# A change to a kernel

A Trainium2 kernel in raw Bass. Each change is traced through the code before it is run; then its result is given, and at the end why.

## The inputs

From the reference program:

~~~python
kernel_name = 'mk_flamingo_gated_d4_seqx_r8_05b618'
~~~

The reference program's inputs, by name, type and shape:

~~~text
x: float32 [8, 128, 128]
ctx_1024: float32 [8, 77, 128]
mask_BxSxS2_ik0: int32 [8, 128, 77]
mask_BxS2_if1: int32 [8, 77]
g_xattn: float32 [4]
g_ffn: float32 [4]
L0_xattn_Wq: float32 [128, 1024]
L0_xattn_Wk: float32 [128, 1024]
L0_xattn_Wv: float32 [128, 1024]
L0_xattn_Wo: float32 [1024, 128]
L0_ffn_w_router: float32 [8, 128]
L0_ffn_w_gate: float32 [256, 128]
L0_ffn_w_down: float32 [8, 128, 256]
L1_xattn_w_kv: float32 [128, 2048]
L1_xattn_w_q: float32 [128, 1024]
L1_xattn_w_out1: float32 [1024, 128]
L1_xattn_w_out2: float32 [128, 128]
L1_xattn_gamma: float32 [128]
L1_ffn_Wg: float32 [128, 8]
L1_ffn_bg: float32 [8]
L1_ffn_W1: float32 [8, 128, 256]
L1_ffn_b1: float32 [8, 256]
L1_ffn_W2: float32 [8, 256, 128]
L1_ffn_b2: float32 [8, 128]
L2_xattn_w_sim: float32 [384]
L2_xattn_b_sim: float32 [1]
L2_xattn_W_qv: float32 [512, 128]
L2_xattn_b_qv: float32 [128]
L2_ffn_gate_w: float32 [8, 128]
L2_ffn_gate_b: float32 [8]
L2_ffn_w1: float32 [8, 128, 512]
L2_ffn_b1: float32 [8, 512]
L2_ffn_w2: float32 [8, 512, 128]
L2_ffn_b2: float32 [8, 128]
L3_xattn_Wq: float32 [128, 128]
L3_xattn_Wk: float32 [128, 128]
L3_xattn_Wv: float32 [128, 128]
L3_xattn_Wo: float32 [128, 128]
L3_ffn_Wr: float32 [128, 8]
L3_ffn_br: float32 [8]
L3_ffn_ln_g: float32 [128]
L3_ffn_ln_b: float32 [128]
L3_ffn_W1: float32 [8, 128, 512]
L3_ffn_b1: float32 [8, 512]
L3_ffn_W2: float32 [8, 512, 128]
L3_ffn_b2: float32 [8, 128]
~~~

## The kernel

This version passes the check below. Parts that the changes do not touch are left out, as marked.

~~~python
from contextlib import ExitStack
import concourse.bass as bass
from concourse import mybir
F32 = mybir.dt.float32
F32R = mybir.dt.float32r
I32 = mybir.dt.int32
ALU = mybir.AluOpType
ACT = mybir.ActivationFunctionType
AX_X = mybir.AxisListType.X
B = 8
S = 128
D = 128
K = 77
H = 16
G = 4
NG = H // G
E = 8
# ... lines 18 to 23 stand in the diff
    def __init__(self, eng, sem):
        self.eng, self.sem, self.n = eng, sem, 0
# ... lines 26 to 35 left out
        self.fills, self.dh, self.scale, self.masked = fills, dh, scale, masked
        self.wide = dh == 64
# ... lines 38 to 51 left out
        for tick in range(NG):
# ... lines 53 to 63 left out
        return None if slot[0] in "XN" else self.BANK[slot[0]][slot[1] % len(self.BANK[slot[0]])]
# ... lines 65 to 67 left out
        base = self.start[bank] + self.first[bank]
        if isinstance(step, int):
            return base + sum(self.bank(s) == bank and self.there(s, e) for e in range(step) for s in self.slots)
        one = self.before(bank, 1)
        return (step - 1) * self.each[bank] + one
    def use(self, kind, n, b):
        slot = next(s for s in self.slots if s[:2] == (kind, n))
        step, bank = b + slot[2], self.bank(slot)
        if isinstance(step, int) and step < 0:
            return bank, self.start[bank] + sum(self.bank(("F", f)) == bank for f in range(n))
        earlier = [s for s in self.slots[:self.slots.index(slot)] if self.bank(s) == bank and self.there(s, step)]
        return bank, self.before(bank, step) + len(earlier)
# ... lines 80 to 88 left out
SHARED = 0
def build(nc, A, out):
    ctx = ExitStack()
    with ctx:
        def sb(name, shape, dt=F32):
            return ctx.enter_context(nc.sbuf_tensor(name, shape, dt))
        sems = {}
        def sem(name):
            if name not in sems:
                sems[name] = ctx.enter_context(nc.semaphore(name))
            return sems[name]
        P = [ctx.enter_context(nc.psum_tensor(f"bank{i}", [128, 512], F32)) for i in range(8)]
        x = sb("x", [S, B, D])
        xn = sb("xn", [S, B, D])
        xnT = sb("xnT", [D, B, S])
        cx = sb("cx", [K, B, D])
        cxT = sb("cxT", [D, B, K])
        ident = sb("ident", [128, 128])
        ones = sb("ones", [128, 128])
        upper = sb("upper", [128, 128])
        gates = sb("gates", [128, 8])
        tg = sb("tg", [128, 8])
        exponent = sb("exponent", [128, 8])
        stats = [sb(f"stats{i}", [128, B, 6]) for i in range(2)]
        mv = [sb(f"mv{i}", [128, B, 2]) for i in range(2)]
# ... lines 114 to 120 stand in the diff
        for n in ("L1o2", "L3q", "L3k", "L3v"):
# ... lines 122 to 138 left out
        va = [sb(f"va{j}", [K, H * 64]) for j in range(2)]
        va8 = [sb(f"va8{j}", [K, H, 32]) for j in range(2)]
        cb = [sb(f"cb{j}", [D, K]) for j in range(2)]
        k3 = sb("k3", [128, K])
        rope = [sb(f"rope{j}", [128, 2, 4, S]) for j in range(2)]
        sc = sb("sc", [S, NG, G, K])
        pr = sb("pr", [S, NG, G, K])
        pT = [sb(f"pT{g}", [K, G, S]) for g in range(NG)]
        mx = sb("mx", [S, NG, G])
        total = sb("total", [S, NG, G])
        rc = sb("rc", [S, NG, G])
        oT = [sb(f"oT{j}", [128, 8, S]) for j in range(2)]
        zT = sb("zT", [D, S])
# ... lines 152 to 163 stand in the diff
        tokens_high = sb("tokens_high", [D, B, S], F32R)
        tokens_low = sb("tokens_low", [D, B, S], F32R)
        w1_high = [sb(f"w1_high{j}", [D, 512], F32R) for j in range(2)]
        w1_low = [sb(f"w1_low{j}", [D, 512], F32R) for j in range(2)]
        lng = sb("lng", [D, 2])
        small = {n: sb(f"r_{n}", [128, B, E]) for n in
# ... lines 170 to 175 stand in the diff
        attended_context = qT[1]
# ... lines 177 to 186 left out
        filled = [sem(f"filled{i}") for i in range(8)]
        taken = [sem(f"taken{i}") for i in range(8)]
        uses, count, attn, ffn = {}, [0] * 8, {}, {}
        def plan_use(key, bank):
            uses[key] = (bank, count[bank])
            count[bank] += 1
        for b in range(B):
            plan_use(("cx", b), b)
        for n in range(4):
# ... lines 196 to 209 left out
            else:
                attn[n] = Attention(PROJECTIONS[n], 8 if n == 3 else 64, 8.0 ** -0.5 if n == 3 else 64.0 ** -0.5,
                                    n != 1, n == 1, SPREAD[n], count)
# ... lines 213 to 222 stand in the diff
                plan_use(("combT", n, 0), 6)
# ... lines 224 to 240 left out
        def out_use(n, i, q):
            after_b2 = isinstance(i, int) and n != SHARED
            return 4 + q % 2, 2 * i + (ffn[n][4 + q % 2] + q // 2 + after_b2)
        def fill(pe, use):
            if positive(use[1]):
                pe.wait_ge(taken[use[0]], use[1])
            return P[use[0]]
        def read(eng, use):
            eng.wait_ge(filled[use[0]], use[1] + 1)
            return P[use[0]]
        def after(eng, use):
            eng.wait_ge(taken[use[0]], use[1] + 1)
        block = ctx.enter_context(nc.Block())
        loads = {}
        def loaded(eng, group):
            eng.wait_ge(sem("ld_" + group), loads[group])
# ... lines 257 to 261 left out
        def want(group, dst, src):
            plan.append((group, dst, src))
            loads[group] = loads.get(group, 0) + 16
        for c_ in range(2):
# ... lines 266 to 297 left out
        for i in range(G):
            want("w3", w["L3o"][32 * i:32 * i + 8, :].rearrange("d (g n) -> d g n", g=NG),
                 A["L3_xattn_Wo"].rearrange("(g i d) n -> i d g n", g=NG, i=G)[i])
# ... lines 301 to 309 stand in the diff
        late_plan = [(w["L1q"][:, :], A["L1_xattn_w_q"]),
# ... lines 311 to 316 left out
        def _(sp):
            for group, dst, src in plan:
# ... lines 319 to 325 stand in the diff
                            if name == "w1":
                                sp.wait_ge(sem(f"w1_split{n}"), 2 * i + (j - 1))
                            elif name == "b1":
                                after(sp, hidden_use(n, i - 1, 2 * j + 1, HIDDEN_BLOCKS[n] - 1))
                            else:
                                sp.wait_ge(filled[5], 2 * i + (ffn[n][5] + j - 1))
# ... lines 332 to 342 stand in the diff
            return int(st in ("y1", "i3"))
        def norm_begin(v, c, st, lo, hi, src):
            o = own(st)
            for t in range(lo, hi):
                last = v.bn_stats(stats[o][:, t, :], src[:, t, :])
            c(last)
            for t in range(lo, hi):
                last = v.bn_aggr(mv[o][:, t, :], stats[o][:, t, :])
            c(last)
            v.tensor_scalar(ve[o][:, lo:hi], mv[o][:, lo:hi, 1], EPS, None, ALU.add).then_inc(sem(f"var_{st}"), hi - lo)
# ... lines 353 to 366 left out
        def norm_half(v, c, st, c_, src, dst):
            norm_begin(v, c, st, 4 * c_, 4 * c_ + 4, src)
            norm_end(v, st, 4 * c_, 4 * c_ + 4, src, dst)
# ... lines 370 to 384 left out
        def between_vector(v, c, n, place):
            norms = between_stages(n)
# ... lines 387 to 392 stand in the diff
                        c(v.scalar_tensor_tensor(yb[:, t, :], yb[:, t, :], mv[1][:, t, 0:1], gamma[:, :], ALU.subtract, ALU.mult))
# ... lines 394 to 421 stand in the diff
# ... lines 422 to 429 left out
        def turn_tensor(pe, st, c_, src):
            use = uses["turn", st, c_]
            bank = fill(pe, use)
            for t in range(4):
                pe.wait_ge(sem(f"out_{st}"), 4 * c_ + t + 1)
                last = nc.tensor.transpose(bank[:, t * S:(t + 1) * S], src[:, 4 * c_ + t, :], ident[:, :])
            last.then_inc(filled[use[0]], 1)
        def turn_scalar(a, st, c_, dst):
# ... lines 438 to 466 stand in the diff
            def step(s, parity):
# ... lines 468 to 488 left out
        def mha_tensor(pe, n):
# ... lines 490 to 528 left out
            def work(kind, g, b, j):
                if kind not in "XN":
# ... lines 531 to 558 left out
                    elif kind == "T":
                        pe.wait_ge(sem(f"weights{n}"), NG * b + (g + 1))
                        for i in range(G):
# ... lines 562 to 571 stand in the diff
                            last = nc.tensor.matmul(bank[32 * i:32 * i + 32, 0:S], va8[j][:, G * g + i, :], pT[g][:, i, :],
# ... lines 573 to 583 left out
                    last.then_inc(filled[use[0]], 1)
            def extra(s, tick):
                if (s, tick) == (1, NG - 1):
                    after(pe, uses["turn", f"a{n}", 1])
# ... lines 588 to 594 stand in the diff
                loaded(pe, "late")
# ... lines 596 to 604 left out
        def mha_vector(v, c, n):
# ... lines 606 to 641 left out
            def work(kind, g, b, j):
# ... lines 643 to 678 left out
                elif kind != "X":
                    use = m.use(kind, g, b)
                    if kind == "Y":
                        bank = read(v, use)
# ... lines 683 to 695 stand in the diff
                    c(v.tensor_scalar(bias0[:, :, :], maskI[:, :, :], 0, NEG, ALU.is_equal, ALU.mult))
                    v.wait_ge(sem("tg"), 1)
# ... lines 698 to 701 left out
        def mha_scalar(a, n):
# ... lines 703 to 724 left out
            def work(kind, g, b, j):
# ... lines 726 to 737 left out
                elif kind != "N":
                    use = m.use(kind, g, b)
                    if kind == "T":
                        bank = read(a, use)
                        nc.scalar.activation(pT[g][:, :, :], bank[0:K, :].rearrange("p (h t) -> p h t", h=G), ACT.Copy)\
# ... lines 743 to 753 stand in the diff
                    if kind == "Z":
                        bank = read(a, use)
                        nc.scalar.activation(zT[:, :], bank[:, 0:S], ACT.Relu).then_inc(taken[use[0]], 1)
# ... lines 757 to 923 left out
        def ffn_loop(eng, unit, biases=None):
# ... lines 925 to 931 left out
        def ffn_tensor(pe, n):
            blocks = HIDDEN_BLOCKS[n]
            width = 128 * blocks
            def hidden(i, q):
                j, c_ = part(i, q)
                if n != SHARED and (j, q) in ((0, 0), (1, 1), (1, 2)):
                    pe.wait_ge(sem(f"w1_split{n}"), 2 * i + (j + 1))
                if n != SHARED and isinstance(i, int) and i == 0:
                    pe.wait_ge(sem(f"tokens_split{n}"), 1)
                for nb in range(blocks):
                    use = hidden_use(n, i, q, nb)
                    bank = fill(pe, use)
                    block, half = slice(nb * 128, (nb + 1) * 128), slice(4 * c_, 4 * c_ + 4)
                    if n == SHARED:
                        last = nc.tensor.matmul(bank[:, :], wg[:, block], xnT[:, half, :], start=True, stop=True)
                    else:
                        nc.tensor.matmul(bank[:, :], w1_high[j][:, block], tokens_high[:, half, :], start=True, stop=False)
                        nc.tensor.matmul(bank[:, :], w1_high[j][:, block], tokens_low[:, half, :], start=False, stop=False)
                        last = nc.tensor.matmul(bank[:, :], w1_low[j][:, block], tokens_high[:, half, :], start=False, stop=True)
                    last.then_inc(filled[use[0]], 1)
            def outputs(i, q):
                j, c_ = part(i, q)
                h = hT[c_ if n == SHARED else q % 2]
                offset = 0 if n == SHARED else width
                if (j, q) in ((0, 0), (1, 1), (1, 2)):
                    pe.wait_ge(sem(f"ld_w2_{n}{j}"), 16 * i + 16)
                use = out_use(n, i, q)
                bank = fill(pe, use)
                for t in range(4):
                    for nb in range(blocks):
                        if n == SHARED:
                            if t == 0:
                                after(pe, hidden_use(n, 0, c_, nb))
                        elif t == 0:
                            after(pe, hidden_use(n, i, q, nb))
                        last = nc.tensor.matmul(bank[:, t * D:(t + 1) * D], h[:, nb, t * S:(t + 1) * S],
                                                we[n][j][:, offset + nb * D:offset + (nb + 1) * D],
                                                start=nb == 0, stop=nb == blocks - 1)
                last.then_inc(filled[use[0]], 1)
# ... lines 971 to 977 left out
            if n == 2:
                turn_first_half(pe, n)
# ... lines 980 to 989 stand in the diff
            if n == SHARED:
                hidden(0, 1)
                pe.wait_ge(sem("chosen"), 1)
# ... lines 993 to 1001 left out
            def biases():
# ... lines 1003 to 1005 left out
                        pe.wait_ge(sem("combined"), n + 1)
                    for t in range(4):
                        last = nc.tensor.transpose(bank[0:E, t * S:(t + 1) * S], small["cb"][:, 4 * c_ + t, :], ident[:, :])
                    last.then_inc(filled[6 + c_], 1)
                for c_ in range(2):
# ... lines 1011 to 1015 left out
                    last.then_inc(filled[4 + c_], 1)
# ... lines 1017 to 1023 stand in the diff
                    bank = read(a, use)
                    if n == SHARED:
                        nc.scalar.activation(hT[q % 2][:, nb, :], bank[:, :], func).then_inc(taken[use[0]], 1)
                    else:
                        j, at = part(i, q)[0], 2 * 128 * blocks + nb
                        if nb == 0 and (j, q) in ((0, 0), (1, 1), (1, 2)):
                            a.wait_ge(sem(f"ld_b1_{n}{j}"), 16 * i + 16)
                        nc.scalar.activation(hT[q % 2][:, nb, :], bank[:, :], func, bias=we[n][j][:, at:at + 1])\
                          .then_inc(taken[use[0]], 1)
            def unit(i, q):
                if q < 3:
                    hidden(i, q + 1)
                elif not isinstance(i, int):
# ... lines 1037 to 1045 stand in the diff
            else:
                def biases():
# ... lines 1048 to 1052 left out
        def ffn_vector(v, c, n):
            s3 = small
            def wide(tile):
                return tile[:, :].unsqueeze(2).to_broadcast([128, B, E])
            def first_largest(values, largest, chosen):
                c(v.tensor_tensor(s3["eq"][:, :, :], values[:, :, :], wide(largest), ALU.is_equal))
                c(v.tensor_tensor(s3["eq"][:, :, :], s3["eq"][:, :, :], s3["pri"][:, :, :], ALU.mult))
                c(v.tensor_reduce(col["km"][:, :], s3["eq"][:, :, :], AX_X, ALU.max))
                c(v.tensor_tensor(chosen[:, :, :], s3["eq"][:, :, :], wide(col["km"]), ALU.is_equal))
# ... lines 1062 to 1065 left out
                v.tensor_copy(s3["L"][:, :, :], logits).then_inc(taken[6], 1)
            else:
                v.tensor_tensor(s3["L"][:, :, :], logits, br[n][:, :].unsqueeze(1).to_broadcast([128, B, E]), ALU.add)\
                 .then_inc(taken[6], 1)
            after(v, use)
            c(v.tensor_reduce(col["m1"][:, :], s3["L"][:, :, :], AX_X, ALU.max))
# ... lines 1072 to 1084 stand in the diff
                v.tensor_tensor(s3["m"][:, :, :], s3["one1"][:, :, :], s3["one2"][:, :, :], ALU.add).then_inc(sem("chosen"), 1)
                v.wait_ge(sem("chosen"), n + 1)
                if n == SHARED:
                    c(v.tensor_tensor(s3["ex"][:, :, :], s3["ex"][:, :, :], wide(col["rz"]), ALU.mult))
                c(v.tensor_tensor(s3["ex"][:, :, :], s3["ex"][:, :, :], s3["m"][:, :, :], ALU.mult))
# ... lines 1090 to 1092 left out
                    v.scalar_tensor_tensor(s3["ex"][:, :, :], rank, CAPACITY + 0.5, s3["ex"][:, :, :], ALU.is_lt, ALU.mult)\
# ... lines 1094 to 1099 left out
                c(v.tensor_scalar(col["km"][:, :], col["km"][:, :], tg[:, 4 + n:5 + n], None, ALU.mult))
                v.tensor_tensor(s3["cb"][:, :, :], s3["ex"][:, :, :], wide(col["km"]), ALU.mult).then_inc(sem("combined"), 1)
            v.wait_ge(sem("combined"), n + 1)
            def unit(i, q):
# ... lines 1104 to 1113 left out
                for t in range(4):
                    tile = 4 * c_ + t
                    last = v.scalar_tensor_tensor(x[:, tile, :], bank[:, t * D:(t + 1) * D],
                                                  s3["cb"][:, tile, bass.ds(2 * i + j, 1)], x[:, tile, :], ALU.mult, ALU.add)
# ... lines 1118 to 1125 stand in the diff
                    bank = read(v, use)
                    v.wait_ge(taken[use[0]], use[1])
                    xs = x[:, 4 * c_:4 * c_ + 4, :]
                    v.tensor_tensor(xs, xs, bank[:, :].rearrange("p (t d) -> p t d", t=4), ALU.add).then_inc(taken[4 + c_], 1)
                if n == 1:
                    loaded(v, "w2")
                    v.tensor_scalar(c3[:, :, :], cxT[:, :, :], wsim[:, 2:3], wsim[:, 0:1], ALU.mult, ALU.add).then_inc(sem("c3"), 1)
                    v.tensor_scalar(c2[:, :, :], cxT[:, :, :], wsim[:, 1:2], None, ALU.mult).then_inc(sem("c3"), 1)
                if n == 2:
                    loaded(v, "w3")
# ... lines 1136 to 1141 stand in the diff
            g.memset(ident[:, :], 0.0).then_inc(sem("identity"), 1)
            g.memset(exponent[:, :], -0.5).then_inc(sem("identity"), 1)
            g.wait_ge(sem("identity"), 2)
            g.affine_select(out=ident[:, :], in_=ident[:, :], compare_op=ALU.not_equal, fill=1.0, base=0,
                            pattern=[[-1, 128]], channel_multiplier=1).then_inc(sem("identity"), 1)
# ... lines 1147 to 1169 left out
            g.affine_select(out=headmask[:, :], in_=headmask[:, :], compare_op=ALU.is_ge, fill=0.0, base=7,
                            pattern=[[8, H]], channel_multiplier=-1).then_inc(done, 1)
            g.wait_ge(done, 10 + E)
            g.wait_ge(sem("cleared"), 3)
# ... lines 1174 to 1191 stand in the diff
        CONSTANTS = 10 + E
        @block.tensor
        def _(pe):
# ... lines 1195 to 1199 left out
            for n in range(4):
                turn_tensor(pe, f"a{n}", 0, xn)
                if n == 2:
# ... lines 1203 to 1209 stand in the diff
            nc.scalar.activation(tg[:, :], gates[:, :], ACT.Tanh).then_inc(sem("tg"), 1)
# ... lines 1211 to 1213 left out
            for n in range(4):
# ... lines 1215 to 1220 left out
                if n == 0:
                    after(a, attn[0].use("Y", 0, B - 1))
                    for dst, src in late_plan:
# ... lines 1224 to 1231 stand in the diff
            for c_ in range(2):
# ... lines 1233 to 1235 left out
            for n in range(4):
# ... lines 1237 to 1239 left out
                if n == 2:
# ... lines 1241 to 1247 stand in the diff
    from concourse.bass_utils import run_bass_kernel_spmd as _run
# ... lines 1249 to 1283 left out
~~~

## The check

Each version is built for the chip and then run in the instruction-level simulator with its race detector on. The run must end, and the outputs must be finite and agree with the reference within bounds. A version can fail by a data race, a semaphore race, a deadlock, NaN or inf, wrong values, a read of memory that it has not written, or a refusal by the build. The simulator fills memory that was never written with NaN and refuses most reads of bytes that still belong to an earlier tile. The race detector takes semaphore waits and drains, with what follows from them, as order. Queue order serves between TensorE's matmuls and transposes, except in the row-tile case below; on another engine it does not order a compute instruction's write after an earlier compute instruction's read, whatever the distance. It also counts as data races, when nothing orders them, two engines on one PSUM bank and 32-partition quadrant, reads included; two matmuls from different row tiles of one tiling mode into one bank and quadrant; and two Pool instructions in which different Q7 cores both read or both write the same 16 partitions, the cores being counted from each operand's start partition. A wait on an engine's compute instruction covers its earlier compute instructions. Most reads of SBUF or PSUM bytes last written under another tensor's name are refused, padding included.

## Change 1, to the kernel above

~~~diff
--- before.py
+++ after.py
@@ -18,6 +18,11 @@
 HALF = 4 * S
 UNITS = 2 * E
 CAPACITY = 160
+TILES = B * S // 128 + E - 1
+REGION = B * S
+ROWS = E * REGION + 128
+CARGO = 2 * D + 2
+NOWHERE = 1.0e6
 NEG = -1.0e30
 EPS = 1e-5
 class Chain:
@@ -114,7 +119,10 @@
         ve = [sb(f"ve{i}", [128, B]) for i in range(2)]
         rstd = [sb(f"rstd{i}", [128, B]) for i in range(2)]
         w = {}
-        for n in ("L0q", "L0qs", "L0k", "L0ks", "L0v", "L0o"):
+        wide_weights = sb("wide_weights", [D, 4, H * 64])
+        for i, n in enumerate(("L0q", "L0k", "L0v", "L0o")):
+            w[n] = wide_weights[:, i, :]
+        for n in ("L0qs", "L0ks"):
             w[n] = sb(n, [D, H * 64])
         for n in "qkvo":
             w["L1" + n] = w["L0" + n]
@@ -152,12 +160,12 @@
         yb = sb("yb", [S, B, D])
         wr = {n: sb(f"wr{n}", [D, E]) for n in range(4)}
         br = {n: sb(f"br{n}", [128, E]) for n in (1, 2, 3)}
-        b2 = {n: sb(f"b2{n}", [E, D]) for n in (1, 2, 3)}
+        b2 = {n: sb(f"b2{n}", [E, D]) for n in (1, 2)}
         wg = sb("wg", [D, 2 * 128])
         row = {n: 2 * 128 * HIDDEN_BLOCKS[n] + HIDDEN_BLOCKS[n] if n else 2 * D for n in range(4)}
-        we = {n: [sb(f"we{n}{j}", [128, row[n]]) for j in range(2)] for n in range(4)}
+        we = {n: [sb(f"we{n}{j}", [128, row[n]]) for j in range(2)] for n in range(3)}
         EXPERT_PARTS = {0: {"w2": slice(0, row[0])}}
-        for n in (1, 2, 3):
+        for n in (1, 2):
             m = 128 * HIDDEN_BLOCKS[n]
             EXPERT_PARTS[n] = {"w1": slice(0, m), "b1": slice(2 * m, 2 * m + HIDDEN_BLOCKS[n]), "w2": slice(m, 2 * m)}
         hT = [sb(f"hT{j}", [128, 4, HALF]) for j in range(2)]
@@ -170,6 +178,28 @@
                  ("L", "L2", "ex", "eq", "one1", "one2", "pri", "cb", "m")}
         col = {n: sb(f"c_{n}", [128, B]) for n in ("m1", "m2", "z", "rz", "km", "s")}
         combT = sb("combT", [E, B, S])
+        cargo = sb("cargo", [S, B, CARGO])
+        arrived = cargo[:, :, D:2 * D]
+        counted = {n: sb(f"n_{n}", [128] + shape) for n, shape in
+                   (("base", [1, E]), ("thr", [E, 8]), ("tri", [E, E]), ("slot", [TILES, E]))}
+        integers = sb("integers", [128, TILES, E], I32)
+        route3 = {n: sb(f"t_{n}", [128] + shape) for n, shape in
+                  (("sum", [1, E]), ("over", [E, 8]), ("tiles", [E]), ("before", [E, E]), ("upto", [E]), ("past", [TILES, E]),
+                   ("cut", [TILES, E]), ("expert", [TILES]), ("gone", [TILES]), ("row", [TILES]), ("pos", [B, E]))}
+        position = sb("position", [128, B], I32)
+        table = sb("table", [128, 2 * TILES], I32)
+        far = sb("far", [128, ROWS // 128])
+        tile_b1 = sb("tile_b1", [128, 4, 4])
+        tile_row = sb("tile_row", [128, TILES], I32)
+        tile_w1 = [hT[0][:, k, :] for k in range(4)]
+        tile_hidden = [hT[1][:, k, :].rearrange("p (n t) -> p n t", n=4) for k in range(2)]
+        tile_in = [rope[0][:, :, :, :].rearrange("p a n t -> p (a n t)")[:, CARGO * k:CARGO * (k + 1)] for k in range(3)]
+        tile_xT = [rope[1][:, 0, k, :] for k in range(2)]
+        tile_sum = [rope[1][:, 0, 2 + k, :] for k in range(2)]
+        tile_out = [rope[1][:, 1, k, :] for k in range(3)]
+        tile_w2 = wide_weights[:, :, :].rearrange("p a (b f) -> p (a b) f", b=2)
+        tile_b2 = w["L0qs"][:, :].rearrange("p (e d) -> p e d", e=E)
+        sent = nc.dram_tensor("sent", (ROWS, CARGO), F32, kind="Internal").ap()
         c3 = sc[:, 0:2, :, :].rearrange("p a b k -> p (a b) k")
         c2 = sc[:, 2:4, :, :].rearrange("p a b k -> p (a b) k")
         aT = pT
@@ -213,10 +243,16 @@
                 count[:] = attn[n].end()
             for c_ in range(2):
                 plan_use(("turn", f"f{n}", c_), 6 + c_)
-            plan_use(("logits", n), 6)
             if n == 3:
                 for c_ in range(2):
-                    plan_use(("turn", "i3", c_), 4 + c_)
+                    plan_use(("logits", n, c_), 4 + c_)
+                    plan_use(("rank", n, c_), 6 + c_)
+                for i in range(TILES):
+                    plan_use(("tile_in", i), i % 2)
+                    plan_use(("tile_hidden", i), 2 + i % 2)
+                    plan_use(("tile_out", i), 4 + i % 2)
+                continue
+            plan_use(("logits", n), 6)
             if n == SHARED:
                 plan_use("rank", 7)
             else:
@@ -301,9 +337,8 @@
         want("w3", validI[:, :, :], A["mask_BxS2_if1"].rearrange("(a b) k -> a b k", a=1).to_broadcast([128, B, K]))
         want("f3", wr[3][:, :], A["L3_ffn_Wr"])
         want("f3", br[3][:, :], all_rows(A["L3_ffn_br"], E))
-        want("f3", b2[3][:, :], A["L3_ffn_b2"])
         want("f3", lng[:, :], A["L3_ffn_ln"])
-        for n in (1, 2, 3):
+        for n in (1, 2):
             for j in range(2):
                 for name, columns in EXPERT_PARTS[n].items():
                     want(f"{name}_{n}{j}", we[n][j][:, columns], A[f"L{n}_experts"][j][:, columns])
@@ -319,7 +354,16 @@
                 if group == "w3":
                     sp.wait_ge(sem("cleared"), 3)
                 sp.dma_start(dst, src).then_inc(sem("ld_" + group), 16)
-            for n in range(4):
+            for n in range(3):
+                if n == 1:
+                    sp.wait_ge(sem("far"), 1)
+                    sp.dma_start(sent.rearrange("(p j) c -> p j c", p=128)[:, :, CARGO - 1:CARGO], far[:, :].unsqueeze(2),
+                                 allow_slow_non_contiguous=True).then_inc(sem("unsent"), 16)
+                if n == 2:
+                    after(sp, attn[1].use("Y", 0, B - 1))
+                    sp.dma_start(tile_w2, A["L3_experts"][:, :, 512:1024].rearrange("e p f -> p e f")).then_inc(sem("ld_tile_w2"), 16)
+                    sp.dma_start(tile_b2, A["L3_ffn_b2"].rearrange("(a e) d -> a e d", a=1).to_broadcast([128, E, D]))\
+                      .then_inc(sem("ld_tile_b2"), 16)
                 with sp.Fori(1, E // 2) as i:
                     for j in range(2):
                         for name, columns in EXPERT_PARTS[n].items():
@@ -332,11 +376,30 @@
                             sp.dma_start(we[n][j][:, columns],
                                          A[f"L{n}_experts"][bass.ds(2 * i + j, 1), :, columns].rearrange("a p f -> (a p) f"))\
                               .then_inc(sem(f"ld_{name}_{n}{j}"), 16)
-            for c_ in range(2):
-                after(sp, out_use(3, E // 2 - 1, 2 * c_ + 1))
-                sp.dma_start(out[4 * c_:4 * c_ + 4].rearrange("b t d -> t b d"), x[:, 4 * c_:4 * c_ + 4, :])\
-                  .then_inc(sem("stored"), 16)
-            sp.wait_ge(sem("stored"), 32)
+            sp.wait_ge(sem("table"), 1)
+            expert = [sp.value_load(table[0:1, TILES + i:TILES + i + 1], min_val=0, max_val=E - 1) for i in range(TILES)]
+            start = [sp.value_load(table[0:1, i:i + 1], min_val=0, max_val=ROWS - 128) for i in range(TILES)]
+            def fetch_weights(i):
+                if i >= 4:
+                    after(sp, uses["tile_hidden", i - 4])
+                source = A["L3_experts"][bass.ds(expert[i], 1), :, :].rearrange("a p f -> (a p) f")
+                sp.dma_start(tile_w1[i % 4], source[:, 0:512]).then_inc(sem(f"ld_tile_w1{i % 4}"), 16)
+                sp.dma_start(tile_b1[:, i % 4, :], source[:, 1024:1028]).then_inc(sem(f"ld_tile_w1{i % 4}"), 16)
+            def fetch_tokens(i):
+                if i >= 3:
+                    sp.wait_ge(sem("tile_done"), i - 2)
+                sp.dma_start(tile_in[i % 3], sent[bass.ds(start[i], 128), :]).then_inc(sem(f"ld_tile_in{i % 3}"), 16)
+            for i in range(4):
+                fetch_weights(i)
+            sp.wait_ge(sem("sent"), 16 * B)
+            for i in range(3):
+                fetch_tokens(i)
+            for i in range(3, TILES):
+                if i + 1 < TILES:
+                    fetch_weights(i + 1)
+                fetch_tokens(i)
+            for k in range(3):
+                sp.wait_ge(sem(f"stored{k}"), 16 * ((TILES - k + 2) // 3))
         def one(tile, b):
             return tile[:, bass.ds(b, 1), :].rearrange("p a n -> p (a n)")
         def own(st):
@@ -387,6 +450,8 @@
             for where, stage, t in between_order(n):
                 if where != place:
                     continue
+                if n == 3 and (stage, t) == (1, B - 1):
+                    locate(v, c, 0)
                 if stage:
                     st = norms[stage - 1]
                     if st == "y1":
@@ -394,28 +459,27 @@
                         v.wait_ge(sem("rstd_y1"), t + 1)
                         c(v.scalar_tensor_tensor(x[:, t, :], yb[:, t, :], rstd[1][:, t:t + 1], x[:, t, :], ALU.mult, ALU.add))
                     else:
-                        src, dst = (xn, yb) if st == "i3" else (x, xn)
+                        src, dst = (xn, cargo[:, :, 0:D]) if st == "i3" else (arrived if n == 3 else x, xn)
                         norm_end(v, st, t, t + 1, src, dst)
                 if stage < len(norms):
                     st = norms[stage]
                     if st == "i3":
                         v.wait_ge(sem("out_f3"), t + 1)
-                    norm_begin(v, c, st, t, t + 1, {"y1": yb, "i3": xn}.get(st, x))
+                    norm_begin(v, c, st, t, t + 1, {"y1": yb, "i3": xn, "f3": arrived}.get(st, x))
         def between_pool(g, n):
             norms = between_stages(n)
             for _, stage, t in between_order(n):
-                if n != SHARED and (stage, t) == (0, B - 1):
+                if n in (1, 2) and (stage, t) == (0, B - 1):
                     split_tokens(g, n, 0)
                 if stage < len(norms):
                     norm_root(g, norms[stage], t, t + 1)
-            if n != SHARED:
+            if n in (1, 2):
                 split_tokens(g, n, 1)
         def split_tokens(g, n, c_):
-            src = attended_context if n == 3 else xnT
             g.wait_ge(*rooted[-1])
-            after(g, uses["turn", "i3" if n == 3 else f"f{n}", c_])
+            after(g, uses["turn", f"f{n}", c_])
             half = slice(4 * c_, 4 * c_ + 4)
-            g.tensor_tensor(tokens_low[:, half, :], src[:, half, :], tokens_high[:, half, :], ALU.subtract)\
+            g.tensor_tensor(tokens_low[:, half, :], xnT[:, half, :], tokens_high[:, half, :], ALU.subtract)\
              .then_inc(sem(f"tokens_split{n}"), 1)
         def split_expert(g, n, i, j):
             width = 128 * HIDDEN_BLOCKS[n]
@@ -438,29 +502,22 @@
             use = uses["turn", st, c_]
             bank = read(a, use)
             tiles = bank[:, :].rearrange("p (t s) -> p t s", t=4)
-            for to in (dst,) + ((tokens_high,) if st in ("f1", "f2", "i3") else ()):
-                to = to[:, 4 * c_:4 * c_ + 4, :]
-                if st == "i3":
-                    last = nc.scalar.activation(to, tiles, ACT.Identity, bias=lng[:, 1:2], scale=lng[:, 0:1])
-                else:
-                    last = nc.scalar.activation(to, tiles, ACT.Copy)
+            for to in (dst,) + ((tokens_high,) if st in ("f1", "f2") else ()):
+                last = nc.scalar.activation(to[:, 4 * c_:4 * c_ + 4, :], tiles, ACT.Copy)
             last.then_inc(taken[use[0]], 1)
         def turn_first_half(pe, n):
             turn_tensor(pe, f"f{n}", 0, xn)
-            if n == 3:
-                turn_tensor(pe, "i3", 0, yb)
         def take_first_half(a, n):
             turn_scalar(a, f"f{n}", 0, xnT)
-            if n == 3:
-                loaded(a, "f3")
-                turn_scalar(a, "i3", 0, attended_context)
         def route_half(pe, n, c_):
+            use = uses["logits", n, c_] if n == 3 else uses["logits", n]
             if c_ == 0:
                 loaded(pe, f"f{n}")
-                fill(pe, uses["logits", n])
+            if c_ == 0 or n == 3:
+                fill(pe, use)
             after(pe, uses["turn", f"f{n}", c_])
             for t in range(4 * c_, 4 * c_ + 4):
-                last = nc.tensor.matmul(P[uses["logits", n][0]][:, t * E:(t + 1) * E], xnT[:, t, :], wr[n][:, :],
+                last = nc.tensor.matmul(P[use[0]][:, t * E:(t + 1) * E], xnT[:, t, :], wr[n][:, :],
                                         start=True, stop=True)
             return last
         def rounds(eng, m, project, work, begun=lambda: None, extra=lambda step, tick: None):
@@ -562,10 +619,11 @@
                             last = nc.tensor.transpose(bank[0:K, i * S:(i + 1) * S], pr[:, g, i, :], ident[:, :])
                     elif kind == "A" and m.wide:
                         after(pe, m.use("T", g, b))
-                        for i in range(2):
-                            h = G * g + 2 * i
-                            last = nc.tensor.matmul(bank[:, 2 * i * S:2 * (i + 1) * S], va[j][:, h * 64:(h + 2) * 64],
-                                                    pT[g][:, 2 * i:2 * i + 2, :], start=True, stop=True)
+                        for i in range(G):
+                            h = G * g + i
+                            p_ = slice(64 * (i % 2), 64 * (i % 2) + 64)
+                            last = nc.tensor.matmul(bank[p_, i // 2 * S:(i // 2 + 1) * S], va[j][:, h * 64:(h + 1) * 64],
+                                                    pT[g][:, i, :], start=True, stop=True)
                     elif kind == "A":
                         after(pe, m.use("T", g, b))
                         for i in range(G):
@@ -588,7 +646,9 @@
                 if (s, tick) == (B, 1):
                     turn_first_half(pe, n)
                 if (s, tick) == (B, 2):
-                    route_half(pe, n, 0)
+                    last = route_half(pe, n, 0)
+                    if n == 3:
+                        last.then_inc(filled[uses["logits", n, 0][0]], 1)
             if n:
                 loaded(pe, f"w{n}")
             if n == 1:
@@ -683,13 +743,15 @@
                         if n == 1:
                             v.tensor_copy(one(yb, b), bank[:, 0:D]).then_inc(taken[use[0]], 1)
                         else:
-                            v.scalar_tensor_tensor(one(x, b), bank[:, 0:D], tg[:, n:n + 1], one(x, b), ALU.mult, ALU.add)\
-                             .then_inc(taken[use[0]], 1)
+                            v.scalar_tensor_tensor(one(arrived if n == 3 else x, b), bank[:, 0:D], tg[:, n:n + 1], one(x, b),
+                                                   ALU.mult, ALU.add).then_inc(taken[use[0]], 1)
             def extra(s, tick):
                 for place, stage, t in between_order(n):
                     if place == (s, tick) and stage == 0:
                         after(v, m.use("Y", 0, t))
                 between_vector(v, c, n, (s, tick))
+                if n == 3 and (s, tick) == (B, 2):
+                    choose(v, c, 0)
             def begun():
                 if n == 0:
                     loaded(v, "mask")
@@ -743,11 +805,9 @@
                           .then_inc(taken[use[0]], 1)
                     if kind == "A" and m.wide:
                         bank = read(a, use)
-                        for e in range(2):
-                            p_ = slice(64 * e, 64 * e + 64)
-                            last = nc.scalar.activation(oT[j][p_, 2 * g:2 * g + 2, :],
-                                                        bank[p_, :].rearrange("p (i e t) -> p i e t", i=2, e=2)[:, :, e, :], ACT.Copy)
-                        last.then_inc(taken[use[0]], 1)
+                        nc.scalar.activation(oT[j][:, 2 * g:2 * g + 2, :],
+                                             bank[:, 0:2 * S].rearrange("p (i t) -> p i t", i=2), ACT.Copy)\
+                          .then_inc(taken[use[0]], 1)
                     if kind == "A" and not m.wide:
                         bank = read(a, use)
                         nc.scalar.activation(oT[j][:, g, :], bank[:, 0:S], ACT.Copy).then_inc(taken[use[0]], 1)
@@ -980,10 +1040,6 @@
                 route_half(pe, n, 0)
             turn_tensor(pe, f"f{n}", 1, xn)
             route_half(pe, n, 1).then_inc(filled[uses["logits", n][0]], 1)
-            if n == 3:
-                turn_tensor(pe, "i3", 1, yb)
-                for c_ in range(2):
-                    after(pe, uses["turn", "i3", c_])
             hidden(0, 0)
             if n != SHARED:
                 pe.wait_ge(sem(f"tokens_split{n}"), 2)
@@ -1017,7 +1073,7 @@
             ffn_loop(pe, unit, biases if n != SHARED else None)
         def ffn_scalar(a, n):
             blocks = HIDDEN_BLOCKS[n]
-            func = {0: ACT.Silu, 1: ACT.Relu, 2: ACT.Gelu, 3: ACT.Relu}[n]
+            func = {0: ACT.Silu, 1: ACT.Relu, 2: ACT.Gelu}[n]
             def hidden(i, q):
                 for nb in range(blocks):
                     use = hidden_use(n, i, q, nb)
@@ -1037,9 +1093,6 @@
                     hidden(i + 1, 0)
             a.wait_ge(sem("route_max"), n + 1)
             nc.scalar.activation(small["ex"][:, :, :], small["ex"][:, :, :], ACT.Exp).then_inc(sem("route_exp"), 1)
-            if n == 3:
-                loaded(a, "f3")
-                turn_scalar(a, "i3", 1, attended_context)
             hidden(0, 0)
             if n == SHARED:
                 hidden(0, 1)
@@ -1072,13 +1125,10 @@
             v.tensor_tensor(s3["ex"][:, :, :], s3["L"][:, :, :], wide(col["m1"]), ALU.subtract).then_inc(sem("route_max"), 1)
             first_largest(s3["L"], col["m1"], s3["one1"])
             v.wait_ge(sem("route_exp"), n + 1)
-            if n in (0, 3):
+            if n == SHARED:
                 c(v.tensor_reduce(col["z"][:, :], s3["ex"][:, :, :], AX_X, ALU.add))
                 c(v.reciprocal(col["rz"][:, :], col["z"][:, :]))
-            if n == 3:
-                c(v.tensor_scalar(s3["m"][:, :, :], s3["one1"][:, :, :], tg[:, 7:8], None, ALU.mult))
-                v.tensor_tensor(s3["cb"][:, :, :], s3["m"][:, :, :], wide(col["rz"]), ALU.mult).then_inc(sem("combined"), 1)
-            else:
+            if n < 3:
                 c(v.scalar_tensor_tensor(s3["L2"][:, :, :], s3["one1"][:, :, :], -3.0e38, s3["L"][:, :, :], ALU.mult, ALU.add))
                 c(v.tensor_reduce(col["m2"][:, :], s3["L2"][:, :, :], AX_X, ALU.max))
                 first_largest(s3["L2"], col["m2"], s3["one2"])
@@ -1118,8 +1168,7 @@
                 last.then_inc(taken[use[0]], 1)
                 if isinstance(i, int) and q % 2:
                     after(v, use)
-                    if n < 3:
-                        norm_half(v, c, f"a{n + 1}", c_, x, xn)
+                    norm_half(v, c, f"a{n + 1}", c_, x, xn)
             def biases():
                 for c_ in range(2):
                     use = uses["b2", n, c_]
@@ -1136,6 +1185,197 @@
                     c(v.tensor_scalar(bias3[:, :, :], validI[:, :, :], 0, NEG, ALU.is_equal, ALU.mult))
                     c(v.tensor_tensor(bias3[:, :, :], bias3[:, :, :], causal[:, :].unsqueeze(1).to_broadcast([S, B, K]), ALU.min))
             ffn_loop(v, unit, biases if n != SHARED else None)
+        def lane(tile, i):
+            return tile[:, i:i + 1]
+        def choose(v, c, h):
+            half = slice(4 * h, 4 * h + 4)
+            parts = {n: small[n][:, half, :] for n in ("L", "ex", "eq", "one1", "pri")}
+            columns = {n: col[n][:, half] for n in ("m1", "km")}
+            def wide(name):
+                return columns[name].unsqueeze(2).to_broadcast([128, 4, E])
+            if h == 0:
+                loaded(v, "f3")
+            use = uses["logits", 3, h]
+            logits = read(v, use)[:, 4 * E * h:4 * E * (h + 1)].rearrange("p (t e) -> p t e", t=4)
+            c(v.tensor_tensor(parts["L"], logits, br[3][:, :].unsqueeze(1).to_broadcast([128, 4, E]), ALU.add))
+            c(v.tensor_reduce(columns["m1"], parts["L"], AX_X, ALU.max))
+            v.tensor_tensor(parts["ex"], parts["L"], wide("m1"), ALU.subtract).then_inc(sem("route_max"), 1)
+            c(v.tensor_tensor(parts["eq"], parts["L"], wide("m1"), ALU.is_equal))
+            c(v.tensor_tensor(parts["eq"], parts["eq"], parts["pri"], ALU.mult))
+            c(v.tensor_reduce(columns["km"], parts["eq"], AX_X, ALU.max))
+            v.tensor_tensor(parts["one1"], parts["eq"], wide("km"), ALU.is_equal).then_inc(sem("chosen3"), 1)
+            v.wait_ge(sem("chosen3"), h + 1)
+            if h == 0:
+                v.tensor_reduce(route3["sum"][:, 0, :], parts["one1"].rearrange("p t e -> p e t"), AX_X, ALU.add)\
+                 .then_inc(sem("summed"), 1)
+        def locate(v, c, h):
+            half = slice(4 * h, 4 * h + 4)
+            z, rz = col["z"][:, half], col["rz"][:, half]
+            v.wait_ge(sem("route_exp"), 4 + h)
+            c(v.tensor_reduce(z, small["ex"][:, half, :], AX_X, ALU.add))
+            c(v.reciprocal(rz, z))
+            v.tensor_scalar(cargo[:, half, 2 * D], rz, tg[:, 7:8], None, ALU.mult).then_inc(sem("gated"), 1)
+            rank = read(v, uses["rank", 3, h])[:, 0:4 * E].rearrange("p (t e) -> p t e", t=4)
+            pos = route3["pos"][:, half, :]
+            c(v.tensor_tensor(pos, rank, counted["base"][:, :, :].to_broadcast([128, 4, E]), ALU.add))
+            c(v.tensor_tensor(pos, pos, small["one1"][:, half, :], ALU.mult))
+            v.tensor_reduce(position[:, half], pos, AX_X, ALU.add).then_inc(sem("placed"), 1)
+        def list_tiles(v, c):
+            use = uses["rank", 3, 1]
+            r = {n: t[0:1] for n, t in route3.items()}
+            k = {n: t[0:1] for n, t in counted.items()}
+            total = read(v, use)[0:1, 4 * E:5 * E]
+            c(v.tensor_tensor(r["over"], total.unsqueeze(2).to_broadcast([1, E, 8]), k["thr"], ALU.is_gt))
+            c(v.tensor_reduce(r["tiles"], r["over"], AX_X, ALU.add))
+            c(v.tensor_tensor(r["before"], r["tiles"].unsqueeze(1).to_broadcast([1, E, E]), k["tri"], ALU.mult))
+            c(v.tensor_reduce(r["upto"], r["before"], AX_X, ALU.add))
+            c(v.tensor_tensor(r["past"], r["upto"].unsqueeze(1).to_broadcast([1, TILES, E]), k["slot"], ALU.is_le))
+            c(v.tensor_tensor(r["cut"], r["past"], r["tiles"].unsqueeze(1).to_broadcast([1, TILES, E]), ALU.mult))
+            c(v.tensor_reduce(r["expert"], r["past"], AX_X, ALU.add))
+            c(v.tensor_reduce(r["gone"], r["cut"], AX_X, ALU.add))
+            c(v.tensor_scalar(table[0:1, TILES:2 * TILES], r["expert"], float(E - 1), None, ALU.min))
+            c(v.scalar_tensor_tensor(r["row"], r["expert"], float(REGION // 128), r["gone"], ALU.mult, ALU.subtract))
+            c(v.tensor_tensor(r["row"], r["row"], k["slot"][:, :, 0], ALU.add))
+            v.tensor_scalar(table[0:1, 0:TILES], r["row"], float(E * REGION // 128), 128.0, ALU.min, ALU.mult)\
+             .then_inc(sem("table"), 1)
+        def rank_half(pe, h):
+            use = uses["rank", 3, h]
+            bank = fill(pe, use)
+            pe.wait_ge(sem("chosen3"), h + 1)
+            chosen = small["one1"]
+            if h == 0:
+                nc.tensor.matmul(bank[:, 0:4 * E], upper[:, :], chosen[:, 0:4, :], start=True, stop=False)
+            else:
+                pe.wait_ge(sem("summed"), 1)
+                nc.tensor.matmul(bank[:, 0:5 * E], ones[:, :], route3["sum"][:, :, :].to_broadcast([128, 5, E]),
+                                 start=True, stop=False)
+                nc.tensor.matmul(bank[:, 0:4 * E], upper[:, :], chosen[:, 4:8, :], start=False, stop=False, skip_group_check=True)
+            most = 3 + h
+            for t in range(most):
+                last = nc.tensor.matmul(bank[:, (t + 1) * E:(4 + h) * E], ones[:, :],
+                                        chosen[:, 4 * h + t:4 * h + t + 1, :].to_broadcast([128, most - t, E]),
+                                        start=False, stop=t == most - 1, skip_group_check=t < most - 1)
+            last.then_inc(filled[use[0]], 1)
+        def sparse_tensor(pe):
+            rank_half(pe, 0)
+            turn_tensor(pe, "f3", 1, xn)
+            route_half(pe, 3, 1).then_inc(filled[uses["logits", 3, 1][0]], 1)
+            rank_half(pe, 1)
+            pe.wait_ge(sem("table"), 1)
+            expert = [pe.value_load(table[0:1, TILES + i:TILES + i + 1], min_val=0, max_val=E - 1) for i in range(TILES)]
+            def turn(i):
+                use = uses["tile_in", i]
+                bank = fill(pe, use)
+                pe.wait_ge(sem(f"ld_tile_in{i % 3}"), 16 * (i // 3 + 1))
+                nc.tensor.transpose(bank[:, 0:128], tile_in[i % 3][:, 0:D], ident[:, :]).then_inc(filled[use[0]], 1)
+            def hidden(i):
+                use = uses["tile_hidden", i]
+                bank = fill(pe, use)
+                pe.wait_ge(sem(f"ld_tile_w1{i % 4}"), 32 * (i // 4 + 1))
+                after(pe, uses["tile_in", i])
+                for nb in range(4):
+                    last = nc.tensor.matmul(bank[:, nb * 128:(nb + 1) * 128], tile_w1[i % 4][:, nb * 128:(nb + 1) * 128],
+                                            tile_xT[i % 2], start=True, stop=True)
+                last.then_inc(filled[use[0]], 1)
+            def outputs(i):
+                use = uses["tile_out", i]
+                bank = fill(pe, use)
+                after(pe, uses["tile_hidden", i])
+                for nb in range(4):
+                    block = tile_w2[:, bass.ds(expert[i], 1), nb * D:(nb + 1) * D].rearrange("p a d -> p (a d)")
+                    last = nc.tensor.matmul(bank[:, 0:D], tile_hidden[i % 2][:, nb, :], block, start=nb == 0, stop=nb == 3)
+                last.then_inc(filled[use[0]], 1)
+            pe.wait_ge(sem("ld_tile_w2"), 16)
+            turn(0)
+            turn(1)
+            hidden(0)
+            for i in range(TILES):
+                if i + 2 < TILES:
+                    turn(i + 2)
+                if i + 1 < TILES:
+                    hidden(i + 1)
+                outputs(i)
+        def sparse_scalar(a):
+            for h in range(2):
+                half = small["ex"][:, 4 * h:4 * h + 4, :]
+                if h:
+                    turn_scalar(a, "f3", 1, xnT)
+                a.wait_ge(sem("route_max"), 4 + h)
+                nc.scalar.activation(half, half, ACT.Exp).then_inc(sem("route_exp"), 1)
+            def turn(i):
+                use = uses["tile_in", i]
+                bank = read(a, use)
+                nc.scalar.activation(tile_xT[i % 2], bank[:, 0:128], ACT.Identity, bias=lng[:, 1:2], scale=lng[:, 0:1])\
+                  .then_inc(taken[use[0]], 1)
+            def hidden(i):
+                use = uses["tile_hidden", i]
+                bank = read(a, use)
+                if i >= 2:
+                    read(a, uses["tile_out", i - 2])
+                for nb in range(4):
+                    last = nc.scalar.activation(tile_hidden[i % 2][:, nb, :], bank[:, nb * 128:(nb + 1) * 128], ACT.Relu,
+                                                bias=tile_b1[:, i % 4, nb:nb + 1])
+                last.then_inc(taken[use[0]], 1)
+            loaded(a, "f3")
+            turn(0)
+            turn(1)
+            for i in range(TILES):
+                hidden(i)
+                if i + 2 < TILES:
+                    turn(i + 2)
+        def sparse_vector(v, c):
+            choose(v, c, 1)
+            locate(v, c, 1)
+            list_tiles(v, c)
+            expert = [v.value_load(table[0:1, TILES + i:TILES + i + 1], min_val=0, max_val=E - 1) for i in range(TILES)]
+            v.wait_ge(sem("ld_tile_b2"), 16)
+            for i in range(TILES):
+                use = uses["tile_out", i]
+                tokens = tile_in[i % 3]
+                v.wait_ge(sem(f"ld_tile_in{i % 3}"), 16 * (i // 3 + 1))
+                v.tensor_copy(tile_row[:, i:i + 1], tokens[:, CARGO - 1:CARGO])
+                bank = read(v, use)
+                biases = tile_b2[:, bass.ds(expert[i], 1), :].rearrange("p a d -> p (a d)")
+                v.tensor_tensor(tile_sum[i % 2], bank[:, 0:D], biases, ALU.add).then_inc(taken[use[0]], 1)
+                after(v, use)
+                if i >= 3:
+                    v.wait_ge(sem(f"stored{i % 3}"), 16 * (i // 3))
+                v.scalar_tensor_tensor(tile_out[i % 3], tile_sum[i % 2], tokens[:, 2 * D:2 * D + 1], tokens[:, D:2 * D],
+                                       ALU.mult, ALU.add).then_inc(sem("tile_done"), 1)
+        def sparse_pool(g):
+            flat = out.rearrange("b t d -> (b t) d")
+            g.wait_ge(sem("unsent"), 16)
+            for h in range(2):
+                g.wait_ge(sem("placed"), h + 1)
+                g.wait_ge(sem("gated"), h + 1)
+                g.wait_ge(sem("out_i3"), 4 * h + 4)
+                for t in range(4 * h, 4 * h + 4):
+                    g.indirect_dma_start(out=sent, out_offset=bass.IndirectOffsetOnAxis(ap=position[:, t:t + 1], axis=0),
+                                         in_=cargo[:, t, :], in_offset=None).then_inc(sem("sent"), 16)
+            for i in range(TILES):
+                g.wait_ge(sem("tile_done"), i + 1)
+                g.indirect_dma_start(out=flat, out_offset=bass.IndirectOffsetOnAxis(ap=tile_row[:, i:i + 1], axis=0),
+                                     in_=tile_out[i % 3], in_offset=None, bounds_check=B * S - 1, oob_is_err=False)\
+                 .then_inc(sem(f"stored{i % 3}"), 16)
+        def sparse_constants(g):
+            g.memset(far[:, :], NOWHERE).then_inc(sem("far"), 1)
+            step = sem("integers")
+            n = 0
+            for name, pattern, base, spread in (("rows", [[128, B]], 0, 1), ("base", [[0, 1], [REGION, E]], -1, 0),
+                                                ("thr", [[0, E], [128, 8]], 0, 0), ("tri", [[1, E], [-1, E]], 0, 0),
+                                                ("slot", [[1, TILES], [0, E]], 0, 0)):
+                if name == "rows":
+                    ints, floats = integers[:, 0, 0:B], cargo[:, :, CARGO - 1]
+                else:
+                    ints, floats = integers[:, 0:pattern[0][1], :], counted[name][:, :, :]
+                g.iota(ints, pattern=pattern, base=base, channel_multiplier=spread).then_inc(step, 1)
+                g.wait_ge(step, n + 1)
+                if name == "tri":
+                    g.tensor_scalar(floats, ints, 0, None, ALU.is_ge).then_inc(step, 1)
+                else:
+                    g.tensor_copy(floats, ints).then_inc(step, 1)
+                n += 2
+                g.wait_ge(step, n)
         @block.gpsimd
         def _(g):
             done = sem("constants")
@@ -1174,18 +1414,22 @@
             for n in range(4):
                 for c_ in range(2 if n else 0):
                     norm_root(g, f"a{n}", 4 * c_, 4 * c_ + 4)
+                if n == 1:
+                    sparse_constants(g)
                 if n != 2:
                     mha_pool(g, n)
                 elif n == 2:
                     g.wait_ge(*rooted[-1])
-                if n != SHARED:
+                if n in (1, 2):
                     if n == 1:
                         g.wait_ge(*rooted[-1])
                     for j in range(2):
                         split_expert(g, n, 0, j)
                         g.wait_ge(sem(f"w1_split{n}"), j + 1)
                 between_pool(g, n)
-                if n != SHARED:
+                if n == 3:
+                    sparse_pool(g)
+                elif n != SHARED:
                     with g.Fori(1, E // 2) as i:
                         for j in range(2):
                             split_expert(g, n, i, j)
@@ -1203,7 +1447,10 @@
                     coat_tensor(pe)
                 else:
                     mha_tensor(pe, n)
-                ffn_tensor(pe, n)
+                if n == 3:
+                    sparse_tensor(pe)
+                else:
+                    ffn_tensor(pe, n)
         @block.scalar
         def _(a):
             loaded(a, "gates")
@@ -1224,8 +1471,11 @@
                         nc.scalar.dma_start(dst, src).then_inc(sem("ld_late"), 16)
                 if n == 2:
                     take_first_half(a, n)
-                turn_scalar(a, f"f{n}", 1, xnT)
-                ffn_scalar(a, n)
+                if n == 3:
+                    sparse_scalar(a)
+                else:
+                    turn_scalar(a, f"f{n}", 1, xnT)
+                    ffn_scalar(a, n)
         @block.vector
         def _(v):
             c = Chain(v, sem("vector"))
@@ -1241,7 +1491,10 @@
                     coat_vector(v, c)
                 else:
                     mha_vector(v, c, n)
-                ffn_vector(v, c, n)
+                if n == 3:
+                    sparse_vector(v, c)
+                else:
+                    ffn_vector(v, c, n)
 def kernel(**inputs):
     import numpy as _np
     import concourse.bacc as _bacc
~~~

### Trace

1. The diff, hunk by hunk.
 - Constants: TILES = 8+7 = 15, REGION = 1024, ROWS = 8320, CARGO = 258.
 - `wide_weights` [128,4,1024] replaces four L0 weight tensors.
 - `b2`, `we` and the expert parts lose n=3.
 - New: `cargo`, `counted`, `integers`, `route3`, `position`, `table`, `far`, views on hT, rope and weights, and DRAM `sent`.
 - Bank plan, n=3: logits 4/5, rank 6/7, tile_in 0/1, tile_hidden 2/3, tile_out 4/5.
 - SP: fill of `sent`, tile_w2 and tile_b2 loads, tile fetches, final waits on `stored`.
 - Between stages: `arrived` replaces x, `cargo` replaces yb, `locate` is inserted, and Pool splits only for n=1,2.
 - Turns, `route_half` and wide A matmuls/evacuation change.
 - The dense n=3 FFN goes; `choose`, `locate`, `list_tiles`, `rank_half` and five sparse routines come in. The engine bodies call them.

2. Space. `cargo` adds 8256 B. `integers` and `counted` add about 1.5 KiB and `route3` about 2 KiB. we[3] (about 8.2 KB if it has four blocks, as the tile code suggests) and b2[3] are removed. Growth is a few KiB, and the total cannot be formed.

3. Wide A. For i=0..3 the outputs are partitions 0:64, 64:128, 0:64, 64:128, with columns 0:S twice and then S:2S twice. Does the second `start=True` in a quadrant hurt? By the Trainium skill's PSUM page it clears bits, not data, and nothing accumulates here. The old copy took head e from partition half e at pair i, and the new layout puts head 2i+e there. The copy of `bank[:, 0:2 * S]` matches.

4. Cargo columns: 0:128 is the i3 norm, 128:256 is `arrived`, 256 the gate, 257 the row id p+128b. Scatters wait `placed`, `gated` and `out_i3`. The vector increments cover the earlier Y writes, and the Pool step wait covers column 257. `unsent` orders the fill of `sent` before the scatters.

5. Rank. For h=0, upper covers columns 0:32 and ones adds chosen t to columns (t+1)E:4E. For h=1, the sum of the first half goes to 0:5E, and t=0..3 fills (t+1)E:5E, so 4E:5E holds the total. Base is 1024e-1, which fits an inclusive rank. `thr` counts tiles, and `upto` is an inclusive prefix because tri is row minus column >= 0. A used-up slot gives 64-total+slot, clamped to 64, so start is 8192 = ROWS-128. This is in bounds.

6. Table loads. Does the vector read experts before they land? That column is written under `c(...)` before the final instruction, and only the start column is left outside the chain. SP and PE wait `table`.

7. Tile buffers.
 - w1 slot i%4 is refilled after `after(sp, uses["tile_hidden", i - 4])`, with two loads counted as 32 per round.
 - Token slot i%3 is refilled after `tile_done` >= i-2, so tile i-3 is finished.
 - tile_sum[0] at i=2 overwrites what stt 0 read. `after(v, use)` at i=1 waits on a later vector instruction, which covers stt 0.
 - tile_out at i=3 waits `stored0` >= 16. The final waits are 80 for each k.

8. Unused rows of `sent` have only column 257 written (`far`). Tail rows and idle slots therefore load unwritten columns 0:257, and the transposes read them. Whether the simulator tags Internal DRAM so, or carries NaN through a transpose, is not shown. The output rows are dropped by `bounds_check=B * S - 1`. This remains a risk rather than a shown failure.

9. Order of `locate(v, c, 0)`. It needs `route_exp` 4 and rank(3,0), which need `choose(v, c, 0)` at (B,2). The place of stage (1, B-1) lies in left-out lines. On PE, rank_half(0) stands before `turn_tensor(pe, "f3", 1, xn)`, so a later place closes.

10. PSUM bookkeeping, bank by bank. The rule is that each planned use has one `filled` and one `taken` increment, and the next `fill` does `pe.wait_ge(taken[use[0]], use[1])`. Let bank 4 have N uses before n=3 routing.
 - logits(3,0) is use N. `fill` waits taken[4] >= N. PE increments filled[4] at (B,2).
 - The reader in `choose` is `logits = read(v, use)[...]`, then `c(v.tensor_tensor(parts["L"], logits, ...))`. Is taken[4] incremented? The old line had `.then_inc(taken[6], 1)` followed by `after(v, use)`. The new one has neither.
 - `c` is `Chain(v, sem("vector"))`, built with one semaphore and called here with the instruction alone. It is given no bank.

11. Does another instruction supply it? In n=3 after logits, taken[4] and taken[5] are touched only by `v.tensor_tensor(tile_sum[i % 2], ...).then_inc(taken[use[0]], 1)`. That runs after `read(v, use)` of tile_out, so after PE filled it. `route_max`, `chosen3` and `summed` are different semaphores. The removed i3 turns would have released banks 4/5, but their plan entries are gone as well.

12. Follow bank 4 to tile 0. `plan_use(("tile_out", 0), 4)` gives index N+1. PE runs turn(0), turn(1), hidden(0), turn(2), hidden(1), then `outputs(0)`, where `fill` waits taken[4] >= N+1. The value stays at N. The only later increment comes from the vector at tile 0, which waits filled[4] >= N+2, and that comes from the matmuls behind this wait. PE and Vector wait on each other. Bank 5 has the same defect at tile 1.

13. Do banks 6 and 7 stall earlier? turn f3 is released by `turn_scalar`. rank(3,0) and rank(3,1) follow on 6 and 7, also without a `taken` increment, but no later use of those banks is planned. Banks 0 to 3: tile_in and tile_hidden are released by ScalarE, so those do not stall.

14. Weighing. The missing release of logits banks 4 and 5 stops PE at outputs(0) on every schedule. SP then waits for `tile_done` without end. The unwritten columns of `sent` are loaded slightly earlier and could be reported first, but only if DRAM reads or transposed NaN are reported. The forecast is a hang at the first tile_out.

Verdict before the run: it deadlocks (chance of passing: 4 in 100).

### Result

The version was refused by the build.

~~~text
ValueError: Not accumulating in float32! This might be a precision bug. Fix or silence `with nc.allow_low_precision(reason=...):`
  line 535, in step: extra(s, NG - 1)
  line 752, in extra: between_vector(v, c, n, (s, tick))
  line 454, in between_vector: locate(v, c, 0)
  line 1222, in locate: v.tensor_reduce(position[:, half], pos, AX_X, ALU.add).then_inc(sem("placed"), 1)
~~~

## Trying a fix

The build refuses line 1222: `v.tensor_reduce(position[:, half], pos, AX_X, ALU.add)`. The change declares `position` as I32, so this sum over E = 8 products has an integer output. The other printed reductions of the new routing write F32 tiles. The scatter still needs integer offsets, so the repair here sums in F32, waits for that sum, and converts with a plain copy that carries `placed`. `col["m2"]` is free here, because `choose` replaces the only printed code that uses it. Steps 10 to 12 hold as a second fault behind this refusal: `choose` reads logits banks 4 and 5 and never increments `taken`, although `tile_out` counts those uses. Here the instruction that reads `logits` supplies that increment, followed by a wait.

~~~diff
--- before.py
+++ after.py
@@ -1198,5 +1198,7 @@
             use = uses["logits", 3, h]
             logits = read(v, use)[:, 4 * E * h:4 * E * (h + 1)].rearrange("p (t e) -> p t e", t=4)
-            c(v.tensor_tensor(parts["L"], logits, br[3][:, :].unsqueeze(1).to_broadcast([128, 4, E]), ALU.add))
+            v.tensor_tensor(parts["L"], logits, br[3][:, :].unsqueeze(1).to_broadcast([128, 4, E]), ALU.add)\
+             .then_inc(taken[use[0]], 1)
+            after(v, use)
             c(v.tensor_reduce(columns["m1"], parts["L"], AX_X, ALU.max))
             v.tensor_tensor(parts["ex"], parts["L"], wide("m1"), ALU.subtract).then_inc(sem("route_max"), 1)
@@ -1220,5 +1222,6 @@
             c(v.tensor_tensor(pos, rank, counted["base"][:, :, :].to_broadcast([128, 4, E]), ALU.add))
             c(v.tensor_tensor(pos, pos, small["one1"][:, half, :], ALU.mult))
-            v.tensor_reduce(position[:, half], pos, AX_X, ALU.add).then_inc(sem("placed"), 1)
+            c(v.tensor_reduce(col["m2"][:, half], pos, AX_X, ALU.add))
+            v.tensor_copy(position[:, half], col["m2"][:, half]).then_inc(sem("placed"), 1)
         def list_tiles(v, c):
             use = uses["rank", 3, 1]
~~~

The sum now ends in F32 and only the copy converts; its values stay below 8192, so they are exact. Each logits bank gains the one `taken` increment its plan counts, so `outputs(0)` and `outputs(1)` can fill. No space is added, and the two halves use separate columns of `m2`. The main remaining risks are the unwritten columns of `sent` being read and an ordering in the tile loop. A pass is somewhat more likely than not. Chance of passing: 62 in 100.

The patched version produced NaN or inf.

~~~text
NonfiniteError: sent has 25700 nan elements, 77.82218992248062%
~~~

### A second try, on top of the first

The refusal is gone: the build accepts the kernel, and the run now reaches a fault that the refusal hid. The message names `sent`. Its percentage implies 25700 / 0.7782 = 33024 elements, which is 128 * `CARGO`, one block read by `fetch_tokens`. The NaN count is 100 * 257, so 100 rows of that block received no scatter. The fill from `far` writes only column 257 of each row, as step 8 of the trace noted, so columns 0:257 stay unwritten in every row without a token. The repair has to give all 258 columns a finite value before `unsent` releases the scatters. Two fills of 129 columns each do this from a small tile. Pool must then wait for 32. Column 257 keeps `NOWHERE`, so `bounds_check` still drops these rows.

~~~diff
--- before.py
+++ after.py
@@ -189,5 +189,5 @@
         position = sb("position", [128, B], I32)
         table = sb("table", [128, 2 * TILES], I32)
-        far = sb("far", [128, ROWS // 128])
+        far = sb("far", [128, CARGO // 2])
         tile_b1 = sb("tile_b1", [128, 4, 4])
         tile_row = sb("tile_row", [128, TILES], I32)
@@ -358,6 +358,8 @@
                 if n == 1:
                     sp.wait_ge(sem("far"), 1)
-                    sp.dma_start(sent.rearrange("(p j) c -> p j c", p=128)[:, :, CARGO - 1:CARGO], far[:, :].unsqueeze(2),
-                                 allow_slow_non_contiguous=True).then_inc(sem("unsent"), 16)
+                    for a in range(2):
+                        sp.dma_start(sent.rearrange("(p j) c -> p j c", p=128)[:, :, CARGO // 2 * a:CARGO // 2 * (a + 1)],
+                                     far[:, :].unsqueeze(1).to_broadcast([128, ROWS // 128, CARGO // 2]))\
+                          .then_inc(sem("unsent"), 16)
                 if n == 2:
                     after(sp, attn[1].use("Y", 0, B - 1))
@@ -1348,5 +1350,5 @@
         def sparse_pool(g):
             flat = out.rearrange("b t d -> (b t) d")
-            g.wait_ge(sem("unsent"), 16)
+            g.wait_ge(sem("unsent"), 32)
             for h in range(2):
                 g.wait_ge(sem("placed"), h + 1)
~~~

Every row of `sent` becomes finite before any scatter, and 1.0e6 in tokens and gate should stay far below fp32 overflow through two matmuls and the gate product. `far` grows from 65 to 129 columns, 256 bytes a partition, which very likely fits. Each fill writes 8320 runs of 129 elements. The tile loop beyond the first fetch has not been seen to run to its end, so a race or a wrong value there is the larger risk. Chance of passing: 77 in 100.

The patched version passed the check.

The run confirms the last patch, which cures the fault for the check: every column of `sent` is finite before the scatters. It was not run on a chip. The results of the padding rows are dropped with and without the fill, so whether unwritten columns would have changed a kept output there is not shown. The price is a fill of all 258 columns instead of one, plus 256 bytes a partition. The first try's reason for using `col["m2"]` was wrong: `choose` does not replace the printed code that uses it. That code stays in `ffn_vector` for n below 3, and the tile is free in n=3 because those layers come earlier on the Vector engine; that no left-out line uses it is assumed. The NaN message also does not say which fetch stopped the run, so the second try's words "beyond the first fetch" are a guess. The `taken` increments passed only together with the rest, so no run proves them alone. `locate` and `list_tiles` read the rank banks 6 and 7 without a release too, but no later use of those banks is planned.

## Why change 1 failed

The deciding rule for the refusal stands in the message: an accumulating reduction must have a float32 output, unless the code is wrapped in `allow_low_precision`. The builder raises while it traces `locate(v, c, 0)` inside the n=3 `mha_vector`, before `sparse_vector` is traced. Before the change nothing asked for integer offsets, and the dense n=3 loop reached the tokens without them. The int32 writes to `table` come from `tensor_scalar`, and the patch leaves them alone. That the int32 reduction would have given wrong numbers was not run.

The second fault has its own rule: the check requires finite values, and the simulator fills memory that was never written with NaN. A fixed fetch of 128 rows also reads rows that no token reached. Dropping their results through `bounds_check` comes too late, because the run already objects to the NaN in `sent`. Before the change no DRAM buffer stood between the tokens and the experts, so no padding row was ever fetched.

On a chip. The build refuses this version, so no program exists and nothing reaches a chip.

The trace in hindsight. Step 4 relied on `placed` without quoting the instruction that posts it. Step 9 examined `locate` only for its place in the order. Neither set the output `position[:, half]` beside its declaration with `I32`. The declaration and the `ALU.add` were printed, and the check names a refusal by the build; the float32 rule itself is first printed in the message. Step 14 then ranked a run-time hang first, although a build refusal comes before any run.

Step 8 found the unwritten columns of `sent` and left them as a risk. The first patched run showed that the risk was real.

The hang of steps 10 to 12 was not run, because the first patch added the release together with the cure of the refusal. Its arithmetic holds on the printed lines: logits is use N of bank 4, nothing increments `taken[4]`, and `tile_out` 0 waits for N+1. The patched version has `.then_inc(taken[use[0]], 1)` and `after(v, use)` in `choose`. Step 14's words "on every schedule" therefore described a fault that stood behind the refusal.

To carry over. When a change adds a `tensor_reduce` with `ALU.add`, look up the declared dtype of its output: an integer tile there is refused by this build unless `allow_low_precision` is given, so reduce in F32 and convert with a copy. Settle such build checks before ranking hangs. When a fixed-size fetch reads a partly filled buffer, check that every column of the padding rows was written, even if their results are dropped later.
